# A change to a kernel

A Trainium2 kernel in raw Bass. Each change is traced through the code before it is run; then its result is given, and at the end why.

## The inputs

The reference program's inputs, by name, type and shape:

~~~text
L0_attn_x: float32 [8, 512, 128]
L0_attn_params: float32 [16, 36]
L0_attn_Wv: float32 [128, 128]
L0_attn_bv: float32 [128]
L0_attn_Wo: float32 [128, 128]
L0_attn_bo: float32 [128]
L0_ffn_ln1_w: float32 [2, 128]
L0_ffn_ln1_b: float32 [2, 128]
L0_ffn_ln2_w: float32 [2, 128]
L0_ffn_ln2_b: float32 [2, 128]
L0_ffn_wq: float32 [2, 128, 128]
L0_ffn_wk: float32 [2, 128, 128]
L0_ffn_wv: float32 [2, 128, 128]
L0_ffn_wo: float32 [2, 128, 128]
L0_ffn_bq: float32 [2, 128]
L0_ffn_bk: float32 [2, 128]
L0_ffn_bv: float32 [2, 128]
L0_ffn_bo: float32 [2, 128]
L0_ffn_gate_w: float32 [2, 128, 8]
L0_ffn_gate_b: float32 [2, 8]
L0_ffn_e_w1: float32 [2, 8, 128, 512]
L0_ffn_e_b1: float32 [2, 8, 512]
L0_ffn_e_w2: float32 [2, 8, 512, 128]
L0_ffn_e_b2: float32 [2, 8, 128]
L0_c: float32 [8, 128]
L0_wmod: float32 [128, 768]
~~~

## The kernel

This version passes the check below. Parts that the changes do not touch are left out, as marked.

~~~python
from contextlib import ExitStack
import concourse.bass as bass
from concourse import mybir
F32 = mybir.dt.float32
BF16 = mybir.dt.bfloat16
U32 = mybir.dt.uint32
I32 = mybir.dt.int32
ALU = mybir.AluOpType
ACT = mybir.ActivationFunctionType
AX_X = mybir.AxisListType.X
P = 128
EPS = 1e-5
# ... lines 13 to 21 stand in the diff
        return
    eng.wait_ge(sem, value)
def adaln_block(nc, x_in, params, Wv, bv, Wo, bo, ln1_w, ln1_b, ln2_w, ln2_b, wq, wk, wv, wo, bq, bk, bv2, bo2,
                gate_w, gate_b, e_w1, e_b1, e_w2, e_b2, c_in, wmod, out):
    NB, S, D = x_in.shape
    H = params.shape[0]
    HD = D // H
    TC = S // P
    E = gate_w.shape[2]
    FF = e_w1.shape[3]
    FC = FF // P
    L = gate_w.shape[0]
    HG = 4
    G = H // HG
# ... lines 36 to 42 stand in the diff
    K_PARTS = (0, 1, 2, 0, 1, 0)
    NPROD = len(Q_PARTS)
    KROWS = NPROD * HD
    SHIFT_ROW = 64 + KROWS
    STACK_DMAS = NPROD * 2
    SHIFT_DMAS = 4
    with ExitStack() as ctx:
        def sb(name, shape, dt=F32):
            return ctx.enter_context(nc.sbuf_tensor(name, shape, dt))
# ... lines 52 to 57 left out
        ident = sb("ident", [P, P])
        identb = sb("identb", [P, P], BF16)
        mask_q = sb("mask_q", [P, P], BF16)
        mask_k = sb("mask_k", [P, P], BF16)
        head_sel = sb("head_sel", [P, 36])
        ones8 = sb("ones8", [E, P])
        blockdiag = sb("blockdiag", [P, H])
# ... lines 65 to 75 stand in the diff
        wk_sb = sb("wk_sb", [P, L, P])
        wv_sb = sb("wv_sb", [P, L, P])
        wo_sb = sb("wo_sb", [P, L, P])
        w_outer = sb("w_outer", [P, 2, P])
        wo_gated = sb("wo_gated", [P, P])
        tril_rows = sb("tril_rows", [P, HD])
        tril_block = sb("tril_block", [P, P])
        w1_sb = sb("w1_sb", [P, E, FF])
        w2_sb = sb("w2_sb", [P, E, FC, P])
# ... lines 85 to 104 left out
        Vt = [sb(f"Vt{n}", [P, TC, H, 32]) for n in range(2)]
# ... lines 106 to 116 left out
        shift_tok = [sb(f"shift_tok{n}", [P, TC, 2, HG], BF16) for n in range(2)]
        shift = [sb(f"shift{n}", [2 * HG, S], BF16) for n in range(2)]
        av_sb = [sb(f"av_sb{n}", [P, S]) for n in range(2)]
        recip = sb("recip", [P, TC, HG])
        y_sb = sb("y_sb", [P, TC, P])
        yT = sb("yT", [P, S])
        bias_gated = sb("bias_gated", [P, P])
# ... lines 124 to 127 left out
        hid = [work[:, n * FC:(n + 1) * FC, :] for n in range(2)]
# ... lines 129 to 151 left out
        b1_slot = [sb(f"b1_slot{n}", [P, FC]) for n in range(NSLOT)]
        b2_slot = [Vt[0][:, 0, 4 * n:4 * n + 4, :].rearrange("p h d -> p (h d)") for n in range(NSLOT)]
        hT_all = stacks[:, 0:2].rearrange("p a b s -> p (a b s)").bitcast(F32)
        q_dram = nc.dram_tensor("q_parts_dram", [P, 3, S], BF16, kind="Internal").ap()
        k_dram = nc.dram_tensor("k_parts_dram", [P, 3, S], BF16, kind="Internal").ap()
        banks = [psum(f"bank{n}") for n in range(8)]
        SA = banks[0:2]
        ST = banks[2:5]
        AV = banks[5]
# ... lines 161 to 167 stand in the diff
        DVE_SETUP = DVE_MODROW + 1
        s_ld = sem("small_loaded")
        s_x0 = sem("x_first_loaded")
        s_x = sem("x_loaded")
        s_w = sem("expert_weights_loaded")
        s_pool0 = sem("pool_setup_chain")
        s_const = sem("constants_built")
# ... lines 175 to 180 left out
        def attention_names(tag, more=()):
            names = ("stats_done", "rstd_chain", "xn_ready", "xT_ready", "hT_ready", "q_proj", "k_proj", "v_proj",
                     "qf_ready", "q_copied", "kf_ready", "k_copied", "q_split_chain", "k_split_chain", "q_split",
                     "k_split", "q_stacked", "k_stacked", "q_spilled", "k_spilled", "v_ready", "scores_q", "max_done", "max_T", "shift_half",
                     "shift_split", "shift_copied", "shift_rows0", "shift_rows1", "scores_k", "exp_done", "av_done", "av_copied", "heads_sel",
                     "recip_done", "y_ready", "yT_done", "yT_copied", "out_proj", "bias_added", "residual_done",
                     "mv_chain") + more
# ... lines 188 to 199 stand in the diff
            "gap_ready", "gap_exp", "gate_chain", "combine_ready", "combine_T", "combineT_copied", "b2_ready",
            "b2_added", "hidden", "gelu_done", "expert_out", "accumulated")}
        seq = {n: sem(f"s_{n}") for n in (
            "mv_chain", "aggregated", "rstd_chain", "rstd_ready", "xn_ready", "xT_ready", "hT_ready", "logits_ready", "gate_chain",
            "gap_ready", "gap_exp", "both_ready", "both_B", "picked", "loaded0", "loaded1", "loaded2", "loaded3", "hidden", "gelu_done", "expert_out",
            "b2_added", "accumulated", "gated", "added", "stored")}
        seq_loaded = [seq["loaded0"], seq["loaded1"], seq["loaded2"], seq["loaded3"]]
# ... lines 207 to 209 left out
        def tokens(stream, b, c=None):
            if c is None:
                return stream[:, bass.ds(b * S, S)].rearrange("p (c d) -> p c d", c=TC)
            return stream[:, bass.ds(b * S + c * P, P)]
        def batches(eng, ph, body):
            n = ph.first_batch
# ... lines 216 to 221 left out
        def second_pass(i, q, prev, cur, k, lag):
            if k < lag:
                return i - 1, 1 - q, k + STEPS - lag, prev
            return i, q, k - lag, cur
        def first_width(ph, c):
            return (c + 1) * P if ph.causal else S
        def second_low(ph, c):
            return c * P if ph.causal else 0
        block = ctx.enter_context(nc.Block())
        @block.sync
        def _(sp):
            def load(dst, src, **kw):
                sp.dma_start(dst, src, **kw).then_inc(s_ld, 16)
# ... lines 235 to 238 left out
            load(cond[:, :], c_in)
            load(wmod_sb[:, :], wmod)
            load(w_raw[:, 0, :], Wv)
            load(w_raw[:, 1, :], Wo)
            sp.wait_ge(s_const, 1)
            for r in range(HD):
                load(tril_rows[r::HD, 0:r + 1],
# ... lines 246 to 257 stand in the diff
            load(wk_sb[:, :, :], wk.rearrange("l d e -> d l e"))
            load(wv_sb[:, :, :], wv.rearrange("l d e -> d l e"))
            load(wo_sb[:, :, :], wo.rearrange("l d e -> d l e"))
            load(b2_sb[:, :], e_b2[0])
            for b in range(1, NB):
                load_x(b, s_x)
            sp.dma_start(w1_sb[:, :, :], e_w1[0].rearrange("e d f -> d e f")).then_inc(s_w, 16)
            sp.dma_start(w2_sb[:, :, :, :], e_w2[0].rearrange("e (f p) d -> p e f d", p=P)).then_inc(s_w, 16)
            def stack(ph, b, dst, dram, order, spilled, done):
# ... lines 267 to 269 left out
                heads = dram.rearrange("(p a d) r n -> a r d p n", a=2, d=HD)
                for a in range(2):
                    for r, part in enumerate(order):
                        sp.dma_start(dst[a][64 * a + HD * r:64 * a + HD * (r + 1), :, :], heads[a, part]).then_inc(done, 16)
# ... lines 274 to 276 left out
            def spill_k(ph, b):
                if ph.own_k:
                    sp.wait_ge(ph.s["k_split"], b + 1)
                    sp.dma_start(k_dram, k_parts[:, :, :]).then_inc(ph.s["k_spilled"], 16)
            def stack_q(ph, b, q):
                stack(ph, b, Qs[q], q_dram, Q_PARTS, ph.s["q_spilled"], ph.s["q_stacked"])
            def stack_k(ph, b, q):
                if ph.own_k:
                    stack(ph, b, [Ks[q]] * 2, k_dram, K_PARTS, ph.s["k_spilled"], ph.s["k_stacked"])
                else:
                    stack(ph, b, [Ks[q]] * 2, q_dram, K_PARTS, ph.s["q_spilled"], ph.s["k_stacked"])
            def shift_rows(ph, b, q, g):
                sp.wait_ge(ph.s["shift_copied"], b * G + g + 1)
                sp.sem_inc(s_own_sp, 1)
                for n in range(HG):
                    sp.dma_start(Qs[q][n % 2][SHIFT_ROW:SHIFT_ROW + 2, 2 * g + n // 2, :], shift[g % 2][n::HG, :]).then_inc(rows_shifted(ph, g), 16)
            def attention(ph):
                n = ph.first_batch
                spill_q(ph, n)
                spill_k(ph, n)
                stack_q(ph, n, 0)
                stack_k(ph, n, 0)
                def body(i, q, prev, cur, nxt):
                    if prev:
                        shift_rows(ph, i - 1, 1 - q, 3)
                    if cur:
# ... lines 303 to 316 stand in the diff
            attention(layer[1])
            sp.wait_ge(seq["picked"], 1)
            def fill_slots(j):
                for slot in range(NSLOT):
                    n = j * NSLOT + slot
                    sp.sem_inc(s_own_sp, 1)
                    e = sp.value_load(seq_idx[0:1, bass.ds(n, 1)], min_val=0, max_val=E - 1)
                    wait(sp, seq["accumulated"], n - NSLOT + 1)
                    sp.wait_ge(seq["picked"], 1)
                    for dst, src in (
                        (w1_slot[slot], e_w1[1, bass.ds(e, 1), :, :].rearrange("o d f -> (o d) f")),
                        (w2_slot[slot], e_w2[1, bass.ds(e, 1), :, :].rearrange("o (f p) d -> p (o f) d", p=P)),
                        (b1_slot[slot][:, :], cols[:, bass.ds(e * FC + (B1 + E * FC), FC)]),
                        (b2_slot[slot], e_b2[1, bass.ds(e, 1), :].rearrange("o d -> (o d)").partition_broadcast(P)),
# ... lines 331 to 336 left out
        def _(pool):
# ... lines 338 to 351 left out
            select(blockdiag[:, :], [[-HD, H]], ALU.is_ge, 0.0, 0, 1)
            select(blockdiag[:, :], [[HD, H]], ALU.is_ge, 0.0, HD - 1, -1)
# ... lines 354 to 357 left out
            select(head_sel[:, 0:32].rearrange("p (j d) -> p j d", j=HG), [[-32, HG], [-1, HD]], ALU.not_equal, 1.0, 0, 1)
            select(head_sel[:, 32:36], [[-32, HG]], ALU.not_equal, 1.0, -HD, 1)
# ... lines 360 to 362 left out
            pool.memset(rstd2[:, :], 0.0).then_inc(outer.s["tail_done"], 1)
# ... lines 364 to 367 left out
            def wait(eng, sem_, value):
                if isinstance(value, int):
                    if value > 0:
                        eng.wait_ge(sem_, value)
                    return
                eng.wait_ge(sem_, value)
                eng.sem_inc(s_own_pool, 1)
            def normalise(dst, src, mv, s_stats, s_chain, done, ve, rs, n):
                wait(pool, s_stats, n + 1)
                pool.tensor_scalar(ve[:, :], mv[:, :, 1], EPS, None, ALU.add).then_inc(s_chain, 1)
                wait(pool, s_chain, n * 3 + 1)
                pool.tensor_tensor(rs[:, :], ve[:, :], minus_half[:, 0:TC], ALU.pow).then_inc(s_chain, 1)
                pool.tensor_tensor(dst, src, mv[:, :, 0:1].to_broadcast([P, TC, P]), ALU.subtract).then_inc(s_chain, 1)
                wait(pool, s_chain, n * 3 + 3)
                pool.tensor_tensor(dst, dst, rs[:, :].unsqueeze(2).to_broadcast([P, TC, P]), ALU.mult).then_inc(done, 1)
# ... lines 383 to 390 left out
            def attention(ph):
                s = ph.s
                def prep(b):
                    wait(pool, s["xT_ready"], b)
                    normalise(xn[:, :, :], tokens(ph.stream, b - ph.first_batch), mean_var, s["stats_done"], s["rstd_chain"],
                              s["xn_ready"], var_eps, rstd, b)
                def bias(b, q):
                    wait(pool, s["xn_ready"], b + 1)
# ... lines 399 to 410 stand in the diff
                    wait(pool, s["out_proj"], b)
                    pool.tensor_tensor(wo_gated[:, :].unsqueeze(1), w_outer[:, 1, :].unsqueeze(1),
                                       modB[:, bass.ds(b, 1), 0, :], ALU.mult).then_inc(s["wo_gated"], 1)
                def tail(b):
                    t = tokens(yr, b)
                    normalise(t, tokens(xr, b), mean_var2, s["stats2_done"], s["tail_chain"], s["tail_normed"], var_eps2, rstd2, b)
                    wait(pool, s["tail_normed"], b + 1)
                    pool.tensor_tensor(t, t, modB[:, bass.ds(b, 1), 2, :].to_broadcast([P, TC, P]), ALU.mult)\
                        .then_inc(s["tail_scaled"], 1)
                    wait(pool, s["tail_scaled"], b + 1)
                    pool.tensor_tensor(t, t, modB[:, bass.ds(b, 1), 1, :].to_broadcast([P, TC, P]), ALU.add)\
                        .then_inc(s["tail_done"], 1)
                def splits(b):
                    split(q_f, q_parts, s["qf_ready"], s["q_copied"], s["q_split_chain"], s["q_split"], b)
                    if ph.own_k:
                        split(k_f, k_parts, s["kf_ready"], s["k_copied"], s["k_split_chain"], s["k_split"], b)
                prep(ph.first_batch)
                splits(ph.first_batch)
                def body(i, q, prev, cur, nxt):
                    if nxt:
                        prep(i + 1)
                    if cur:
                        bias(i, q)
                    if nxt:
                        splits(i + 1)
                    if prev and ph is outer:
                        tail(i - 1)
                    if cur and ph is outer:
                        gate_wo(i)
                batches(pool, ph, body)
            attention(outer)
            wait(pool, outer.s["residual_done"], NB)
# ... lines 443 to 460 left out
            pool.tensor_scalar(ve_all[:, :], mv_all[:, :, 1], EPS, None, ALU.add).then_inc(seq["rstd_chain"], 1)
# ... lines 462 to 465 left out
            def finish(b):
                wait(pool, seq["accumulated"], b * 2 + 2)
                t = tokens(yr, b)
                pool.tensor_tensor(t, t, modB[:, bass.ds(b, 1), 3, :].to_broadcast([P, TC, P]), ALU.mult)\
# ... lines 470 to 473 left out
                pool.tensor_tensor(o, t, tokens(xr, b), ALU.add).then_inc(seq["added"], 1)
# ... lines 475 to 481 left out
        def _(act):
            act.wait_ge(s_ld, ALL_SMALL)
            act.activation(cond_a[:, :], cond[:, :], ACT.Exp, scale=-1.0).then_inc(s_act0, 1)
            for n in range(2):
                act.wait_ge(s_pe0, 3 + n)
                act.activation(w_outer[:, n, :], (MA, MB)[n][:, 0:P], ACT.Copy).then_inc(s_act0, 1)
            for b in range(NB):
                act.wait_ge(s_pe0, 7 + b)
                act.activation(modB[:, b, :, :].rearrange("p a d -> p (a d)"), (MA, MB)[b % 2][:, :], ACT.Copy)\
                    .then_inc(s_act0, 1)
            def attention(ph):
                s = ph.s
                def copy_hT(b):
                    act.wait_ge(s["xT_ready"], b + 1)
                    wait(act, s["v_proj"], b)
                    if ph is outer:
                        sc = mod_cols[:, 1, bass.ds(b, 1)]
                        bi = mod_cols[:, 0, bass.ds(b, 1)]
                    else:
                        sc, bi = ph.hw, ph.hb
                    act.activation(hT[:, :], MB[:, :], ACT.Identity, bias=bi, scale=sc).then_inc(s["hT_ready"], 1)
                def copy_proj(b, bank, full, parts, bias, s_proj, s_full, s_high, s_split, done):
# ... lines 504 to 507 left out
                    kw = {} if bias is None else {"bias": bias}
                    fn = ACT.Copy if bias is None else ACT.Identity
                    act.activation(full[:, :], bank[:, :], fn, **kw).then_inc(s_full, 1)
                    act.activation(parts[:, 0, :], bank[:, :], fn, **kw).then_inc(s_high, 1)
                def copy_q(b):
                    done = [(s["q_stacked"], 16 * STACK_DMAS)] + ([] if ph.own_k else [(s["k_stacked"], 16 * STACK_DMAS)])
                    copy_proj(b, MA, q_f, q_parts, ph.bq, s["q_proj"], s["qf_ready"], s["q_copied"], s["q_split"], done)
                def copy_k(b):
                    copy_proj(b, MB, k_f, k_parts, ph.bk, s["k_proj"], s["kf_ready"], s["k_copied"], s["k_split"],
                              [(s["k_stacked"], 16 * STACK_DMAS)])
                def exp(b, step, n):
                    u = step * HG + n
                    act.wait_ge(s["scores_k"], b * UNITS + u + 1)
                    wait(act, s["av_done"], b * STEPS + step - 1)
                    w = S - second_low(ph, step % TC)
                    act.activation(probs[u % NPB][:, 0:w], ST[u % 3][:, 0:w], ACT.Exp, scale=SCALE).then_inc(s["exp_done"], 1)
                def copy_av(b, g):
# ... lines 525 to 537 stand in the diff
                        if on:
                            for n in range(HG):
                                exp(b, step, n)
                        b, _, step, on = second_pass(i, q, prev, cur, k, LAG + 1)
                        if on and step % TC == TC - 1:
                            copy_av(b, step // TC)
                        if k == 2 and nxt:
                            copy_hT(i + 1)
                        if k == 3 and nxt:
# ... lines 547 to 553 stand in the diff
            act.wait_ge(outer.s["residual_done"], NB)
            attention(layer[0])
            act.wait_ge(layer[0].s["residual_done"], NB)
            def tok_hT(b):
                act.wait_ge(tok["xT_ready"], b + 1)
                wait(act, tok["hidden"], b * E * FC)
                act.activation(hT[:, :], MA[:, :], ACT.Identity, bias=cols[:, LN2B:LN2B + 1],
                               scale=cols[:, LN2W:LN2W + 1]).then_inc(tok["hT_ready"], 1)
            def tok_experts(b):
                for e in range(E):
                    for f in range(FC):
                        u = e * FC + f
                        act.wait_ge(tok["hidden"], b * (E * FC) + u + 1)
                        if f == 0:
                            wait(act, tok["expert_out"], b * E + e - 1)
                        act.activation(hid[e % 2][:, f, :], HB[f][:, :], ACT.Gelu,
                                       bias=cols[:, B1 + u:B1 + u + 1]).then_inc(tok["gelu_done"], 1)
# ... lines 571 to 580 left out
            for b in range(NB):
                act.wait_ge(seq["xT_ready"], b + 1)
                act.activation(hT_all[:, b * S:(b + 1) * S], (MA, MB)[b % 2][:, :], ACT.Identity, bias=cols[:, LN2B + 1:LN2B + 2],
                               scale=cols[:, LN2W + 1:LN2W + 2], accum_out=hsum[:, b:b + 1]).then_inc(seq["hT_ready"], 1)
            def seq_experts(j):
                for slot in range(NSLOT):
# ... lines 587 to 589 left out
                    for f in range(FC):
                        act.wait_ge(seq["hidden"], n * FC + f + 1)
                        act.activation(hid[slot % 2][:, f, :], HB[f][:, :], ACT.Gelu,
                                       bias=b1_slot[slot][:, f:f + 1]).then_inc(seq["gelu_done"], 1)
# ... lines 594 to 597 left out
        def _(dve):
# ... lines 599 to 603 left out
            for t in Vt:
                link(dve.memset(t[:], 0.0))
                link(dve.memset(t[:, :, :, HD:HD + 1], 1.0))
# ... lines 607 to 609 left out
            dve.wait_ge(s_ld, ALL_SMALL)
            dve.wait_ge(s_act0, 1)
            link(dve.tensor_scalar(cond_b[:, :], cond_a[:, :], 1.0, None, ALU.add))
# ... lines 613 to 616 left out
            link(dve.tensor_tensor(tril_block[:, :].rearrange("p (h j) -> p h j", h=H),
                                   tril_rows[:, :].unsqueeze(1).to_broadcast([P, H, HD]),
                                   blockdiag[:, :].unsqueeze(2).to_broadcast([P, H, HD]), ALU.mult))
            dve.wait_ge(s_pe0, 1)
            link(dve.tensor_copy(condT[:, :], MA[:, 0:NB]))
            assert chain[0] == DVE_CONDT
            dve.wait_ge(s_pe0, 2)
            link(dve.tensor_copy(cols[:, :], MB[:, 0:NROW]))
            dve.wait_ge(s_pe0, 5)
            link(dve.tensor_copy(mod_cols[:, 0, :], MA[:, 256:256 + NB]))
            link(dve.tensor_scalar(mod_cols[:, 1, :], MA[:, 256 + NB:256 + 2 * NB], 1.0, None, ALU.add))
            dve.wait_ge(s_pe0, 6)
            link(dve.tensor_copy(mod_row[:, 1:3, :].rearrange("b a d -> b (a d)"), MB[0:NB, P:3 * P]))
            for n in range(2):
                src = MB[0:NB, 0:P] if n == 0 else MB[0:NB, 3 * P:4 * P]
# ... lines 632 to 636 left out
            link(dve.tensor_scalar(mod_row[:, 2, :], mod_row[:, 2, :], 1.0, None, ALU.add))
# ... lines 638 to 644 left out
            def statistics(stream, b, st, mv, s_chain, done, n):
                if not (isinstance(n, int) and n == 0):
                    settled(done, n)
                for c in range(TC):
                    ins = dve.bn_stats(st[:, c, :], tokens(stream, b, c))
# ... lines 650 to 654 left out
            def attention(ph):
                s = ph.s
                def stats_of(b):
                    if ph is outer:
# ... lines 659 to 663 left out
                    statistics(ph.stream, b - ph.first_batch, stats, mean_var, s["mv_chain"], s["stats_done"], b)
                def maxima(i, k, n):
                    v = k * HG + n
                    dve.wait_ge(s["scores_q"], i * UNITS + v + 1)
                    if v % 16 == 0:
                        wait(dve, s["shift_split"], i * G + k // TC - G + 1)
                    w = first_width(ph, k % TC)
                    dve.tensor_reduce(row_max[:, v:v + 1], SA[v % 2][:, 0:w], AX_X, ALU.max).then_inc(s["max_done"], 1)
                def split_max(b, g):
                    m = b * G + g
                    dve.wait_ge(s["max_done"], b * UNITS + 16 * (g + 1))
                    wait(dve, s["max_T"], m - 1)
                    t = shift_tok[g % 2]
                    rm = row_max[:, 16 * g:16 * g + 16].rearrange("p (c h) -> p c h", h=HG)
                    dve.tensor_scalar(t[:, :, 0, :], rm, -1.0, None, ALU.mult).then_inc(s["shift_half"], 1)
                    dve.wait_ge(s["shift_half"], m + 1)
                    dve.scalar_tensor_tensor(t[:, :, 1, :], rm, -1.0, t[:, :, 0, :], ALU.mult, ALU.subtract)\
                        .then_inc(s["shift_split"], 1)
                def copy_shift(b, g):
# ... lines 683 to 695 stand in the diff
                    dve.reciprocal(recip[:, :, :], m[:, :, 32:36]).then_inc(s["recip_done"], 1)
                    dve.wait_ge(s["recip_done"], b * G + g + 1)
                    if g == 0:
                        wait(dve, s["yT_done"], b)
                    dve.tensor_tensor(y_sb[:, :, 32 * g:32 * g + 32].rearrange("p c (h d) -> p c h d", d=HD),
                                      m[:, :, 0:32].rearrange("p c (h d) -> p c h d", d=HD),
                                      recip[:, :, :].unsqueeze(3).to_broadcast([P, TC, HG, HD]), ALU.mult)\
                        .then_inc(s["y_ready"], 1)
                def residual(b):
                    dve.wait_ge(s["out_proj"], b + 1)
                    dve.wait_ge(s["bias_added"], b + 1)
                    t = tokens(ph.stream, b - ph.first_batch)
                    dve.tensor_tensor(t, MA[:, :].rearrange("p (c d) -> p c d", c=TC), t, ALU.add)\
                        .then_inc(s["residual_done"], 1)
                def tail_stats(b):
                    dve.wait_ge(s["residual_done"], b + 1)
# ... lines 712 to 747 stand in the diff
            attention(layer[0])
            dve.wait_ge(layer[0].s["residual_done"], NB)
            def top_two(lg, t8, ti, tif, gp, s_chain, n0, rows_, nc_):
                dve.sem_inc(s_own_dve, 1)
                for c in range(nc_):
                    dve.max(t8[0:rows_, c, :], lg[0:rows_, c, :]).then_inc(s_chain, 1)
                settled(s_chain, n0 + nc_)
# ... lines 755 to 760 left out
            def tok_gate_a(b):
                dve.wait_ge(tok["logits_ready"], b + 1)
                lg = logits[:, :, :]
                dve.tensor_tensor(lg, MB[:, 0:TC * E].rearrange("p (c e) -> p c e", c=TC),
                                  gate_bias[:, 0, :].unsqueeze(1).to_broadcast([P, TC, E]), ALU.add)\
# ... lines 766 to 769 left out
            def tok_gate_b(b):
# ... lines 771 to 778 left out
                step(dve.tensor_scalar(denom[:, :], gap_exp[:, :], 1.0, None, ALU.add))
                step(dve.reciprocal(weight[:, :, 0], denom[:, :]))
                step(dve.tensor_tensor(weight[:, :, 1], weight[:, :, 0], gap_exp[:, :], ALU.mult))
                for m in range(2):
                    step(dve.tensor_tensor(pick[m][:, :, :], iota8[:, :].unsqueeze(1).to_broadcast([P, TC, E]),
                                           top_idxf[:, :, m:m + 1].to_broadcast([P, TC, E]), ALU.is_equal))
                    step(dve.tensor_tensor(pick[2 + m][:, :, :], pick[m][:, :, :],
                                           weight[:, :, m:m + 1].to_broadcast([P, TC, E]), ALU.mult))
                wait(dve, tok["combine_T"], b)
                wait(dve, tok["accumulated"], b * E)
                dve.tensor_tensor(combine[:, :, :], pick[2][:, :, :], pick[3][:, :, :], ALU.add)\
                    .then_inc(tok["combine_ready"], 1)
                dve.wait_ge(tok["combine_ready"], b + 1)
            def tok_combineT(b):
                dve.wait_ge(tok["combine_T"], b + 1)
                wait(dve, tok["b2_ready"], b)
                dve.tensor_copy(combineT[:, :], MA[0:E, :]).then_inc(tok["combineT_copied"], 1)
            def tok_b2(b):
# ... lines 797 to 799 left out
                dve.tensor_tensor(t, MB[:, :].rearrange("p (c d) -> p c d", c=TC), t, ALU.add).then_inc(tok["b2_added"], 1)
            def tok_accumulate(b, e):
# ... lines 802 to 806 left out
                for c in range(TC):
                    t = tokens(yr, b, c)
                    ins = dve.scalar_tensor_tensor(t, YB[e % 2][:, c * P:(c + 1) * P], combine[:, c, e:e + 1], t,
                                                   ALU.mult, ALU.add)
                ins.then_inc(tok["accumulated"], 1)
            def tok_body(i, prev, nxt):
                if prev:
# ... lines 814 to 816 left out
                for e in range(1, E):
                    tok_accumulate(i, e - 1)
                    if e == 1 and nxt:
# ... lines 820 to 822 left out
                if nxt:
# ... lines 824 to 849 left out
            dve.scalar_tensor_tensor(logits[0:NB, 0, :], MA[0:NB, 0:E], 1.0 / S, gate_bias[0:NB, 1, :], ALU.mult, ALU.add)\
# ... lines 851 to 859 left out
            dve.tensor_scalar(denom[0:NB, 0:1], gap_exp[0:NB, 0:1], 1.0, None, ALU.add).then_inc(seq["gate_chain"], 1)
# ... lines 861 to 866 left out
            for m, src in enumerate((weight, top_idxf)):
                dve.tensor_tensor(seq_both[:, m, :, :], src[0:NB, 0, :].unsqueeze(1).to_broadcast([NB, NB, 2]),
                                  ident[0:NB, 0:NB].unsqueeze(2).to_broadcast([NB, NB, 2]), ALU.mult).then_inc(seq["both_ready"], 1)
            dve.wait_ge(seq["both_B"], 1)
            dve.tensor_copy(seq_idx[0:1, :], MB[0:1, 2 * NB:4 * NB]).then_inc(seq["picked"], 1)
            dve.tensor_copy(seqB[:, :], MB[:, 0:2 * NB]).then_inc(seq["gate_chain"], 1)
            dve.wait_ge(seq["gate_chain"], 8)
            def seq_apply(j):
                for slot in range(NSLOT):
# ... lines 876 to 880 left out
                    for c in range(TC):
                        t = tokens(yr, b, c)
                        ins = dve.scalar_tensor_tensor(t, b2_slot[slot][:, :], w, t, ALU.mult, ALU.add)
# ... lines 884 to 886 left out
                    for c in range(TC):
                        t = tokens(yr, b, c)
                        ins = dve.scalar_tensor_tensor(t, YB[slot % 2][:, c * P:(c + 1) * P], w, t, ALU.mult, ALU.add)
# ... lines 890 to 894 left out
        def _(pe):
            pe.wait_ge(s_ld, ALL_SMALL)
            pe.wait_ge(s_const, 2)
            pe.wait_ge(s_dve0, DVE_SILU)
            pe.transpose(MA[:, 0:NB], cond_b[:, :], ident[0:NB, 0:NB]).then_inc(s_pe0, 1)
            pe.transpose(MB[:, 0:NROW], rows[:, :], ident[0:NROW, 0:NROW]).then_inc(s_pe0, 1)
            pe.wait_ge(s_dve0, DVE_CONDT)
            pe.transpose(MA[:, 0:P], w_raw[:, 0, :], ident[:, :]).then_inc(s_pe0, 1)
            pe.wait_ge(s_dve0, DVE_CONDT + 1)
            pe.transpose(MB[:, 0:P], w_raw[:, 1, :], ident[:, :]).then_inc(s_pe0, 1)
            pe.wait_ge(s_act0, 2)
            for m in range(2):
                ins = pe.matmul(MA[:, 256 + m * NB:256 + (m + 1) * NB], wmod_sb[:, m * P:(m + 1) * P], condT[:, :],
# ... lines 908 to 910 left out
            pe.matmul(MB[0:NB, :], condT[:, :], wmod_sb[:, 2 * P:6 * P], start=True, stop=True).then_inc(s_pe0, 1)
            pe.wait_ge(s_dve0, DVE_MODROW)
            for b in range(NB):
                if b >= 2:
                    pe.wait_ge(s_act0, 3 + b - 1)
                pe.matmul((MA, MB)[b % 2][:, :], batch_row[:, b, :], mod_row[:, :, :].rearrange("b a d -> b (a d)"),
# ... lines 917 to 922 left out
            def attention(ph):
                s = ph.s
                freed = {}
                def take(bank):
                    wait(pe, *freed[bank])
                def max_T(b, g):
                    take("A")
                    pe.wait_ge(s["shift_split"], b * G + g + 1)
                    for c in range(TC):
                        ins = pe.transpose(MA[:, :].bitcast(BF16)[0:2 * HG, c * P:(c + 1) * P],
                                           shift_tok[g % 2][:, c, :, :].rearrange("p a h -> p (a h)"), identb[:, :])
                    ins.then_inc(s["max_T"], 1)
                    freed["A"] = (s["shift_copied"], b * G + g + 1)
                def normed_T(b):
                    take("B")
                    pe.wait_ge(s["xn_ready"], b + 1)
                    transposed(MB, xn).then_inc(s["xT_ready"], 1)
                    freed["B"] = (s["hT_ready"], b + 1)
                def project_q(b):
                    take("A")
                    pe.wait_ge(s["hT_ready"], b + 1)
                    pe.matmul(MA[:, :], ph.wq, hT[:, :], start=True, stop=True).then_inc(s["q_proj"], 1)
                    freed["A"] = (s["q_copied"], b + 1)
                def project_k(b):
                    take("B")
                    pe.wait_ge(s["hT_ready"], b + 1)
                    pe.matmul(MB[:, :], ph.wk, hT[:, :], start=True, stop=True).then_inc(s["k_proj"], 1)
                    freed["B"] = (s["k_copied"], b + 1)
                def project_v(b):
                    take("A")
                    pe.wait_ge(s["hT_ready"], b + 1)
                    for c in range(TC):
                        ins = pe.matmul(MA[:, c * P:(c + 1) * P], hT[:, c * P:(c + 1) * P], ph.wv, start=True, stop=True)
                    ins.then_inc(s["v_proj"], 1)
                    freed["A"] = (s["v_ready"], b + 1)
                def select_heads(b, g):
                    take("B")
                    pe.wait_ge(s["av_copied"], b * G + g + 1)
                    for c in range(TC):
                        ins = pe.matmul(MB[:, c * 36:(c + 1) * 36], av_sb[g % 2][:, c * P:(c + 1) * P], head_sel[:, :],
                                        start=True, stop=True)
                    ins.then_inc(s["heads_sel"], 1)
                    freed["B"] = (s["y_ready"], b * G + g + 1)
                def heads_T(b):
                    take("B")
                    pe.wait_ge(s["y_ready"], b * G + G)
                    transposed(MB, y_sb).then_inc(s["yT_done"], 1)
                    freed["B"] = (s["yT_copied"], b + 1)
                def project_out(b, q):
                    take("A")
                    pe.wait_ge(s["yT_copied"], b + 1)
                    if ph is outer:
# ... lines 975 to 978 left out
                    for c in range(TC):
                        ins = pe.matmul(MA[:, c * P:(c + 1) * P], yT[:, c * P:(c + 1) * P], w, start=True, stop=True)
                    ins.then_inc(s["out_proj"], 1)
                    freed["A"] = (s["residual_done"], b + 1)
                def first(i, q, k, n):
                    g, c = k // TC, k % TC
                    v, h = k * HG + n, g * HG + n
# ... lines 986 to 990 left out
                    ins = pe.matmul(SA[v % 2][:, 0:w], Qs[q][h % 2][0:SHIFT_ROW, h // 2, c * P:(c + 1) * P],
                                    Ks[q][0:SHIFT_ROW, h // 2, 0:w], start=True, stop=not ph.causal)
                    if ph.causal:
                        ins = pe.matmul(SA[v % 2][:, w - P:w], identb[:, :], mask_q[:, :], start=False, stop=True)
                    ins.then_inc(s["scores_q"], 1)
                def second(b, q, step, n):
                    g, c = step // TC, step % TC
                    u, h = step * HG + n, g * HG + n
                    lo = second_low(ph, c)
                    if c == 0 and n == 0:
                        pe.wait_ge(rows_shifted(ph, g), (b * (G // 2) + g // 2 + 1) * (16 * SHIFT_DMAS))
                    wait(pe, s["exp_done"], b * UNITS + u - 2 if u else b * UNITS)
                    ins = pe.matmul(ST[u % 3][:, 0:S - lo], Ks[q][:, h // 2, c * P:(c + 1) * P],
                                    Qs[q][h % 2][:, h // 2, lo:S], start=True, stop=not ph.causal)
                    if ph.causal:
                        ins = pe.matmul(ST[u % 3][:, 0:P], identb[:, :], mask_k[:, :], start=False, stop=True)
                    ins.then_inc(s["scores_k"], 1)
                def weigh(b, q, step):
                    g, c = step // TC, step % TC
                    lo = second_low(ph, c)
                    pe.wait_ge(s["exp_done"], b * UNITS + (step + 1) * HG)
                    if step == 0:
                        pe.wait_ge(s["v_ready"], b + 1)
                    if c == 0:
                        wait(pe, s["av_copied"], b * G + g)
                    for n in range(HG):
                        ins = pe.matmul(AV[32 * n:32 * n + 32, lo:S], Vt[q][:, c, g * HG + n, :],
                                        probs[(step * HG + n) % NPB][:, 0:S - lo], start=(c == 0), stop=(c == TC - 1))
                    ins.then_inc(s["av_done"], 1)
                freed["A"] = freed["B"] = (None, 0)
                normed_T(ph.first_batch)
                project_q(ph.first_batch)
                if ph.own_k:
                    project_k(ph.first_batch)
                project_v(ph.first_batch)
# ... lines 1026 to 1032 stand in the diff
                        for n in range(HG):
                            if on2:
                                second(b2, q2, step2, n)
                            if cur:
                                first(i, q, k, n)
                            if n == 1:
                                if on3:
                                    weigh(b3, q3, step3)
                                if k == 0 and prev:
                                    max_T(i - 1, G - 1)
                                elif k and k % TC == 0 and cur:
                                    max_T(i, k // TC - 1)
                        if k == 2 and nxt:
# ... lines 1046 to 1067 stand in the diff
            attention(layer[0])
            pe.wait_ge(layer[0].s["residual_done"], NB)
            pe.wait_ge(s_w, 32)
            def tok_normed_T(b):
                pe.wait_ge(tok["xn_ready"], b + 1)
                wait(pe, tok["combineT_copied"], b)
                transposed(MA, xn).then_inc(tok["xT_ready"], 1)
            def tok_logits(b):
                pe.wait_ge(tok["hT_ready"], b + 1)
                wait(pe, tok["b2_added"], b)
                for c in range(TC):
                    ins = pe.matmul(MB[:, c * E:(c + 1) * E], hT[:, c * P:(c + 1) * P], gate_sb[:, 0, :],
                                    start=True, stop=True)
                ins.then_inc(tok["logits_ready"], 1)
            def expert_up(sems, n, w1, x):
                for f in range(FC):
                    wait(pe, sems["gelu_done"], n * FC + f - FC + 1)
                    pe.matmul(HB[f][:, :], w1[:, f * P:(f + 1) * P], x, start=True, stop=True).then_inc(sems["hidden"], 1)
            def expert_down(sems, n, par, w2):
                pe.wait_ge(sems["gelu_done"], n * FC + FC)
                wait(pe, sems["accumulated"], n - 1)
                for c in range(TC):
                    for f in range(FC):
                        ins = pe.matmul(YB[par][:, c * P:(c + 1) * P], hid[par][:, f, c * P:(c + 1) * P], w2[:, f, :],
                                        start=(f == 0), stop=(f == FC - 1))
                ins.then_inc(sems["expert_out"], 1)
            def tok_body(i, prev, nxt):
                for e in range(E):
# ... lines 1096 to 1098 left out
                    if e == 1:
                        pe.wait_ge(tok["combine_ready"], i + 1)
                        transposed(MA, combine, rows_=E).then_inc(tok["combine_T"], 1)
                    if e == 2:
                        pe.wait_ge(tok["combineT_copied"], i + 1)
                        pe.wait_ge(tok["logits_copied"], i + 1)
                        for c in range(TC):
                            ins = pe.matmul(MB[:, c * P:(c + 1) * P], combineT[:, c * P:(c + 1) * P], b2_sb[:, :],
                                            start=True, stop=True)
                        ins.then_inc(tok["b2_ready"], 1)
                    if e == E - 1 and nxt:
# ... lines 1110 to 1112 left out
                    elif prev:
                        expert_down(tok, i * E - 1, (E - 1) % 2, w2_sb[:, E - 1, :, :])
                if nxt:
# ... lines 1116 to 1126 left out
            for b in range(NB):
                pe.wait_ge(seq["xn_ready"], b + 1)
                wait(pe, seq["hT_ready"], b - 1)
                transposed((MA, MB)[b % 2], seq_xn[b % 2]).then_inc(seq["xT_ready"], 1)
            pe.wait_ge(seq["hT_ready"], NB)
            pe.matmul(MA[0:NB, 0:E], hsum[:, :], gate_sb[:, 1, :], start=True, stop=True).then_inc(seq["logits_ready"], 1)
            pe.wait_ge(seq["both_ready"], 2)
            pe.matmul(MB[:, 0:4 * NB], ones8[:, :], seq_both[:, :, :, :].rearrange("p m b k -> p (m b k)"),
# ... lines 1135 to 1169 left out
~~~

## The check

Each version is built for the chip and then run in the instruction-level simulator with its race detector on. The run must end, and the outputs must be finite and agree with the reference within bounds. A version can fail by a data race, a semaphore race, a deadlock, NaN or inf, wrong values, a read of memory that it has not written, or a refusal by the build. The simulator fills memory that was never written with NaN and refuses most reads of bytes that still belong to an earlier tile.

## Change 1, to the kernel above

~~~diff
--- before.py
+++ after.py
@@ -13,9 +13,9 @@
 NEG = -1e30
 E_CONST = 2.718281828459045
 class Phase:
-    def __init__(self, s, first_batch, causal, own_k, stream, wq, wk, wv, bq, bk, bvB, hw, hb, n):
+    def __init__(self, s, first_batch, causal, own_k, stream, wq, wk, wv, bq, bk, bv, hw, hb, n):
         self.s, self.first_batch, self.causal, self.own_k, self.stream = s, first_batch, causal, own_k, stream
-        self.wq, self.wk, self.wv, self.bq, self.bk, self.bvB = wq, wk, wv, bq, bk, bvB
+        self.wq, self.wk, self.wv, self.bq, self.bk, self.bv = wq, wk, wv, bq, bk, bv
         self.hw, self.hb, self.n = hw, hb, n
 def wait(eng, sem, value):
     if isinstance(value, int) and value <= 0:
@@ -36,7 +36,8 @@
     PAIRS = H // 2
     STEPS = G * TC
     UNITS = STEPS * HG
-    LAG = 6
+    LAG = 8
+    SEL = 1
     SCALE = float(HD) ** -0.5
     assert D == P and HD == 8 and NB == 8 and STEPS == 16 and E == 8 and L == 2
     Q_PARTS = (0, 0, 0, 1, 1, 2)
@@ -65,11 +66,11 @@
         iota8 = sb("iota8", [P, E])
         minus_half = sb("minus_half", [P, NB * TC])
         e_const = sb("e_const", [P, TC])
-        NROW = 12 + 2 * E * FC
+        NROW = 12 + 2 * E * FC + 1 + L
         rows = sb("rows", [NROW, P])
         cols = sb("cols", [P, NROW])
-        LN1W, LN1B, LN2W, LN2B, BQ, BK, B1 = 0, 2, 4, 6, 8, 10, 12
-        bias_row = sb("bias_row", [P, 6, P])
+        LN1W, LN1B, LN2W, LN2B, BQ, BK, B1, BV = 0, 2, 4, 6, 8, 10, 12, NROW - 1 - L
+        bias_row = sb("bias_row", [P, 1 + L, P])
         gate_bias = sb("gate_bias", [P, L, E])
         gate_sb = sb("gate_sb", [P, L, E])
         wq_sb = sb("wq_sb", [P, L, P])
@@ -161,7 +162,7 @@
         MA, MB = banks[6], banks[7]
         HB = banks[0:4]
         YB = banks[4:6]
-        ALL_SMALL = 16 * (4 + HD + 6 + 1 + 2 + 3 * L + 6)
+        ALL_SMALL = 16 * (4 + HD + 9 + 1 + 2 * L + 6)
         DVE_SILU = 2 * len(Vt) + 2 * len(Ks) + 3
         DVE_CONDT = DVE_SILU + 2
         DVE_MODROW = DVE_CONDT + 13
@@ -188,12 +189,12 @@
             return {n: sem(f"{tag}_{n}") for n in names}
         outer = Phase(attention_names("o", ("wo_gated", "bias_gated", "stats2_done", "tail_chain", "tail_normed",
                                                        "tail_scaled", "tail_done", "mv2_chain")), first_batch=0, causal=False, own_k=False, stream=xr,
-                      wq=tril_block[:, :], wk=None, wv=w_outer[:, 0, :], bq=None, bk=None, bvB=bias_row[:, 0, :],
+                      wq=tril_block[:, :], wk=None, wv=w_outer[:, 0, :], bq=None, bk=None, bv=cols[:, BV:BV + 1],
                       hw=None, hb=None, n=None)
         layer_sems = attention_names("l")
         layer = [Phase(layer_sems, first_batch=n * NB, causal=True, own_k=True, stream=yr,
                        wq=wq_sb[:, n, :], wk=wk_sb[:, n, :], wv=wv_sb[:, n, :],
-                       bq=cols[:, BQ + n:BQ + n + 1], bk=cols[:, BK + n:BK + n + 1], bvB=bias_row[:, 2 + n, :],
+                       bq=cols[:, BQ + n:BQ + n + 1], bk=cols[:, BK + n:BK + n + 1], bv=cols[:, BV + 1 + n:BV + 2 + n],
                        hw=cols[:, LN1W + n:LN1W + n + 1], hb=cols[:, LN1B + n:LN1B + n + 1], n=n) for n in range(2)]
         tok = {n: sem(f"t_{n}") for n in (
             "stats_done", "mv_chain", "rstd_chain", "xn_ready", "xT_ready", "hT_ready", "logits_ready", "logits_copied",
@@ -246,12 +247,12 @@
                      params[:, r * (r + 1) // 2:r * (r + 1) // 2 + r + 1], allow_slow_non_contiguous=(r == 0))
             for n, v in enumerate((ln1_w, ln1_b, ln2_w, ln2_b, bq, bk)):
                 load(rows[2 * n:2 * n + 2, :], v)
-            load(rows[B1:NROW, :], e_b1.rearrange("l e (f p) -> (l e f) p", p=P))
-            load(bias_row[:, 0, :], bv.partition_broadcast(P))
-            load(bias_row[:, 1, :], bo.partition_broadcast(P))
+            load(rows[B1:BV, :], e_b1.rearrange("l e (f p) -> (l e f) p", p=P))
+            load(rows[BV:BV + 1, :], bv.unsqueeze(0))
+            load(rows[BV + 1:NROW, :], bv2)
+            load(bias_row[:, 0, :], bo.partition_broadcast(P))
             for n in range(L):
-                load(bias_row[:, 2 + n, :], bv2[n].partition_broadcast(P))
-                load(bias_row[:, 4 + n, :], bo2[n].partition_broadcast(P))
+                load(bias_row[:, 1 + n, :], bo2[n].partition_broadcast(P))
                 load(gate_bias[:, n, :], gate_b[n].partition_broadcast(P))
             load(gate_sb[:, :, :], gate_w.rearrange("l d e -> d l e"))
             load(wq_sb[:, :, :], wq.rearrange("l d e -> d l e"))
@@ -303,14 +304,15 @@
                         shift_rows(ph, i, q, 0)
                     if nxt:
                         spill_q(ph, i + 1)
-                        stack_q(ph, i + 1, 1 - q)
                         spill_k(ph, i + 1)
                     if cur:
                         shift_rows(ph, i, q, 1)
                     if nxt:
-                        stack_k(ph, i + 1, 1 - q)
+                        stack_q(ph, i + 1, 1 - q)
                     if cur:
                         shift_rows(ph, i, q, 2)
+                    if nxt:
+                        stack_k(ph, i + 1, 1 - q)
                 batches(sp, ph, body)
             attention(outer)
             attention(layer[0])
@@ -399,12 +401,12 @@
                     if ph is outer:
                         ga = modB[:, bass.ds(b, 1), 0, :]
                         wait(pool, s["bias_added"], b)
-                        pool.tensor_tensor(bias_gated[:, :].unsqueeze(1), bias_row[:, 1, :].unsqueeze(1), ga,
+                        pool.tensor_tensor(bias_gated[:, :].unsqueeze(1), bias_row[:, 0, :].unsqueeze(1), ga,
                                            ALU.mult).then_inc(s["bias_gated"], 1)
                         wait(pool, s["bias_gated"], b + 1)
                         row = bias_gated[:, :]
                     else:
-                        row = bias_row[:, 4 + ph.n, :]
+                        row = bias_row[:, 1 + ph.n, :]
                     t = tokens(ph.stream, b - ph.first_batch)
                     pool.tensor_tensor(t, t, row.unsqueeze(1).to_broadcast([P, TC, P]), ALU.add).then_inc(s["bias_added"], 1)
                 def gate_wo(b):
@@ -525,13 +527,19 @@
                     act.wait_ge(s["av_done"], b * STEPS + TC * (g + 1))
                     wait(act, s["heads_sel"], b * G + g - 1)
                     act.activation(av_sb[g % 2][:, :], AV[:, :], ACT.Copy).then_inc(s["av_copied"], 1)
+                def copy_v(b, q):
+                    act.wait_ge(s["v_proj"], b + 1)
+                    wait(act, s["av_done"], (b - 1) * STEPS)
+                    act.activation(Vt[q][:, :, :, 0:HD].rearrange("p c h d -> p (c h) d"),
+                                   MA[:, :].rearrange("p (n d) -> p n d", d=HD), ACT.Copy).then_inc(s["v_ready"], 1)
                 def copy_yT(b):
                     act.wait_ge(s["yT_done"], b + 1)
-                    act.activation(yT[:, :], MB[:, :], ACT.Copy).then_inc(s["yT_copied"], 1)
+                    act.activation(yT[:, :], MB[:, :], ACT.Identity, bias=ph.bv).then_inc(s["yT_copied"], 1)
                 copy_hT(ph.first_batch)
                 copy_q(ph.first_batch)
                 if ph.own_k:
                     copy_k(ph.first_batch)
+                copy_v(ph.first_batch, 0)
                 def body(i, q, prev, cur, nxt):
                     for k in range(STEPS):
                         b, _, step, on = second_pass(i, q, prev, cur, k, LAG)
@@ -547,7 +555,9 @@
                             copy_q(i + 1)
                         if k == 5 and nxt and ph.own_k:
                             copy_k(i + 1)
-                        if k == 8 and prev:
+                        if k == 6 and nxt:
+                            copy_v(i + 1, 1 - q)
+                        if k == LAG + 2 and prev:
                             copy_yT(i - 1)
                 batches(act, ph, body)
             attention(outer)
@@ -683,13 +693,6 @@
                     dve.wait_ge(s["max_T"], b * G + g + 1)
                     wait(dve, rows_shifted(ph, g), (b * (G // 2) + g // 2) * (16 * SHIFT_DMAS))
                     dve.tensor_copy(shift[g % 2][:, :], MA[:, :].bitcast(BF16)[0:2 * HG, 0:S]).then_inc(s["shift_copied"], 1)
-                def values(b, q):
-                    dve.wait_ge(s["v_proj"], b + 1)
-                    wait(dve, s["av_done"], (b - 1) * STEPS)
-                    dve.tensor_tensor(Vt[q][:, :, :, 0:HD].rearrange("p c h d -> p (c h) d"),
-                                      MA[:, :].rearrange("p (n d) -> p n d", d=HD),
-                                      ph.bvB.unsqueeze(1).to_broadcast([P, TC, P]).rearrange("p c (h d) -> p c h d", d=HD),
-                                      ALU.add).then_inc(s["v_ready"], 1)
                 def normalise_heads(b, g):
                     dve.wait_ge(s["heads_sel"], b * G + g + 1)
                     m = MB[:, 0:TC * 36].rearrange("p (c n) -> p c n", c=TC)
@@ -712,36 +715,29 @@
                     wait(dve, s["tail_done"], b + 1)
                     statistics(xr, b, stats2, mean_var2, s["mv2_chain"], s["stats2_done"], b)
                 stats_of(ph.first_batch)
-                values(ph.first_batch, 0)
                 def body(i, q, prev, cur, nxt):
                     for k in range(STEPS):
                         if k == 0 and prev:
                             split_max(i - 1, G - 1)
                         elif k and k % TC == 0 and cur:
                             split_max(i, k // TC - 1)
-                        if cur:
-                            for n in range(HG):
+                        for n in range(HG):
+                            if cur:
                                 maxima(i, k, n)
-                        if k == 0 and prev:
-                            copy_shift(i - 1, G - 1)
-                        elif k and k % TC == 0 and cur:
-                            copy_shift(i, k // TC - 1)
+                            if n == 1 and k == 0 and prev:
+                                copy_shift(i - 1, G - 1)
+                            elif n == 1 and k and k % TC == 0 and cur:
+                                copy_shift(i, k // TC - 1)
                         if k == 0 and nxt:
                             stats_of(i + 1)
-                        if k == 3 and prev:
-                            normalise_heads(i - 1, 2)
-                        if k == 6 and nxt:
-                            values(i + 1, 1 - q)
-                        if k == 7 and prev:
-                            normalise_heads(i - 1, 3)
-                        if k == 9 and prev:
+                        if prev and k % TC == SEL and k <= SEL + 2 * TC:
+                            normalise_heads(i - 1, k // TC + 1)
+                        if k == LAG + 3 and prev:
                             residual(i - 1)
-                        if k == 10 and prev and ph is outer:
+                        if k == LAG + 4 and prev and ph is outer:
                             tail_stats(i - 1)
-                        if k == 11 and cur:
+                        if k == LAG + TC + SEL and cur:
                             normalise_heads(i, 0)
-                        if k == 15 and cur:
-                            normalise_heads(i, 1)
                 batches(dve, ph, body)
             attention(outer)
             dve.wait_ge(outer.s["tail_done"], NB + 1)
@@ -1026,7 +1022,7 @@
                 def body(i, q, prev, cur, nxt):
                     if prev:
                         freed["A"] = (s["shift_copied"], (i - 1) * G + G - 1)
-                        freed["B"] = (s["y_ready"], (i - 1) * G + 2)
+                        freed["B"] = (s["y_ready"], (i - 1) * G + 1)
                     for k in range(STEPS):
                         b2, q2, step2, on2 = second_pass(i, q, prev, cur, k, LAG)
                         b3, q3, step3, on3 = second_pass(i, q, prev, cur, k, LAG + 1)
@@ -1046,22 +1042,18 @@
                             normed_T(i + 1)
                         if k == 3 and nxt:
                             project_q(i + 1)
-                        if k == 3 and prev:
-                            select_heads(i - 1, 2)
+                        if prev and k % TC == SEL and k <= SEL + 2 * TC:
+                            select_heads(i - 1, k // TC + 1)
                         if k == 5 and nxt and ph.own_k:
                             project_k(i + 1)
                         if k == 6 and nxt:
                             project_v(i + 1)
-                        if k == 7 and prev:
-                            select_heads(i - 1, 3)
-                        if k == 8 and prev:
+                        if k == LAG + 2 and prev:
                             heads_T(i - 1)
-                        if k == 9 and prev:
+                        if k == LAG + 3 and prev:
                             project_out(i - 1, 1 - q)
-                        if k == 11 and cur:
+                        if k == LAG + TC + SEL and cur:
                             select_heads(i, 0)
-                        if k == 15 and cur:
-                            select_heads(i, 1)
                 batches(pe, ph, body)
             attention(outer)
             pe.wait_ge(outer.s["residual_done"], NB)
~~~

### Trace

1. Hunks in order.
   - `Phase`: `bvB` becomes `bv`.
   - `LAG` goes from 6 to 8, and `SEL = 1` is new.
   - `rows`/`cols` grow by 1+L, with new index `BV`; `bias_row` shrinks to 1+L.
   - `ALL_SMALL` is recounted.
   - Both Phase constructors pass `bv=cols[...]`.
   - SP loads: `bv` and `bv2` go to `rows`.
   - SP body: `stack_q` and `stack_k` move later.
   - Pool bias: `bias_row` indices change.
   - ACT: new `copy_v` (MA to `Vt`, increments `v_ready`), `copy_yT` adds a bias, `copy_v` is placed at k=6 and `copy_yT` at k=LAG+2.
   - DVE: `values` is removed, `copy_shift` moves after n==1, and the normalise, residual and tail positions change.
   - PE: `freed["B"]` and the positions of `select_heads`, `heads_T` and `project_out` change.

2. Load count. Before the constants wait there are 4 loads, then HD for `tril_rows`. Six norm/bias rows plus `e_b1`, `bv`, `bv2` make 9. `bo` makes 1, `bo2` and `gate_b` make 2L, and the closing six are `gate_sb`, the four weights and `b2_sb`. The total matches `16 * (4 + HD + 9 + 1 + 2 * L + 6)`.

3. Rows. With FC=4 (`HB = banks[0:4]` is indexed by f), NROW = 12+64+3 = 79 and BV = 76. `rows[B1:BV]` holds 64 rows, row 76 holds `bv`, and rows 77 and 78 hold `bv2`. The transpose and `tensor_copy(cols[:, :], MB[:, 0:NROW])` cover all 79, so `cols[:, BV:...]` is written before attention. `bias_row` 0 is `bo` and 1+n is `bo2[n]`; Pool reads 0 and `1 + ph.n`, which agree.

4. Does moving the value bias to `copy_yT` change the values? `y_sb` divides the weighted sum by the `Vt` ones-column sum. The normalised weights add to 1, so a constant per column can be added afterwards. `yT` has D on its partitions, so a [P,1] bias is the right shape for the ACTIVATE. The result is algebraically the same.

5. Could ACT's first write to `Vt` race with the DVE memsets? PE runs `pe.wait_ge(s_dve0, DVE_SILU)` and DVE_SILU counts `2 * len(Vt)` links, so `v_proj` follows the memsets and `copy_v` follows `v_proj`. That is closed. Reading MA on ACT is legal, since the Trainium skill's PSUM page lets ScalarE read PSUM.

6. SP order in body i: shift rows (i-1,3), (i,0), spills of i+1, (i,1), `stack_q`, (i,2), `stack_k`. The rows of (i,1) are copied at k=8 and needed by `second` at k=12. Those of (i,2) are copied at k=12 and needed at k=0 of the next body. The stacks are needed at the next body's k=0. The waits at the head of `stack` are left out; nothing printed contradicts this order.

7. DVE's early `copy_shift`: at k=4 DVE runs `split_max`, then maxima n=0 and n=1, then waits on `max_T`. PE issues `max_T` after `first` n=1, which needs only scores already reduced. No circular wait appears there by itself.

8. Positions with LAG=8. `second` and `exp` run prev step k+8 for k<8. `weigh` and `copy_av` use LAG+1=9: prev step k+7 for k<9. `copy_av` therefore falls at k=12 (g0), then at k=0, 4, 8 of the next body (g1, g2, g3). `select_heads` falls at 13, then 1, 5, 9, each one step later. `heads_T` at 10 needs `y_ready` of g3 from k=9, and `project_out` at 11 needs `yT_copied` from k=10. `freed["B"]` at the body start names y_ready `(i-1)*G+1`, matching the `select_heads(i,0)` at k=13. These agree.

9. `copy_v` at k=6: can its waits be met while ACT stands there? The lines are `act.wait_ge(s["v_proj"], b + 1)` and `wait(act, s["av_done"], (b - 1) * STEPS)`, called as `copy_v(i + 1, 1 - q)`. So b=i+1 and the wait is for `av_done >= i * 16`, meaning that all of batches 0..i-1 are weighed.
   - i=0: the value is 0, and `wait` returns at once.
   - i=1: `copy_v(2, ...)` waits for `av_done >= 16`, so it needs `weigh(0, step 15)`.
   - In general the missing increment is prev step 15.

10. When does PE issue that `weigh`? `return i - 1, 1 - q, k + STEPS - lag, prev` with lag 9 gives 15 at k=8. It waits `pe.wait_ge(s["exp_done"], b * UNITS + (step + 1) * HG)`, which for b=0 is 64, so it needs exps u=60..63 of step 15.

11. When does ACT issue those exps? The first lines of its k loop use lag 8: step k+8 = 15 at k=7. The call `if k == 6 and nxt: copy_v(i + 1, 1 - q)` stands at the end of iteration 6, ahead of iteration 7 in ACT's own stream. The PSUM page of the Trainium skill says the ScalarE queue is strict FIFO, so no later exp can pass the blocked ACTIVATE.

12. State at i=1. By ACT's k=6, exps through step 14 are issued, so `exp_done` reaches 60. PE at k=6 weighs step 13, and at k=7 step 14 (needs `exp_done` 60), if it gets that far. `av_done` thus tops out at 15. At k=7 PE's `second` for u=63 waits `exp_done >= 61`, which ACT cannot give. Even without that wait, `weigh` step 15 at k=8 needs 64. ACT waits for 16 and holds 15; PE waits for an exp behind ACT's wait.

13. Could another engine supply the increment? `av_done` is incremented only by `weigh`, and `exp_done` only by `exp`. Nothing outside the pair breaks the loop. With the old LAG of 6, `weigh` of step 15 fell at k = 15-9 = 6 and its exps at k=5, and the wait sat on DVE, which issues no exps. Now the lag and the engine have both moved while k=6 has stayed.

14. Is the body with both `prev` and `nxt` reached? NB=8, and `copy_yT(i - 1)`, `copy_v(i + 1)` and the other calls rely on middle bodies having all three flags, so i=1 in the outer phase is the first such body.

15. Weighing: the load counts, bias fold, `Vt` initialisation and bank hand-offs close as printed. The wait in `copy_v` closes a cycle between ACT and PE on every schedule, at the second batch of the first attention phase, before any output is stored. The forecast is a hang there.

Verdict before the run: it deadlocks (chance of passing: 3 in 100).

### Result

The version deadlocked.

~~~text
DeadlockException: Deadlock detected!
simulate(): machine quiescent with 9 timeline(s) still parked — deadlock:
  Core 0: PE waits for ACT, ACT waits for PE.
  The program has branches, so an instruction said to be still to come may never run.
  Core 0: PE is stuck at I-11445 (Matmult, kernel.py:999): o_exp_done (Sem142) is 60 and must be >= 61. ACT I-2195 (Activation, kernel.py:525) adds 1 on each pass of its loop, and ACT is stuck in that loop at I-2384; 223 more instructions would add to it.
  Core 0: ACT is stuck at I-2384 (Activation, kernel.py:533): o_av_done (Sem143) is 15 and must be >= 16. PE I-11118 (Matmult, kernel.py:1013) adds 1 on each pass of its loop, and PE is stuck in that loop at I-11445; 56 more instructions would add to it.
  Core 0: PL is stuck at I-1406 (EventSemaphore, just before kernel.py:379): o_stats2_done (Sem156) is 0 and must be >= 1. DVE I-6928 (BNStatsAggregate, kernel.py:663) would add 1, but comes 73 instructions after I-6777, where DVE is stuck; 3 more instructions would add to it.
  Core 0: SP is stuck at I-209 (EventSemaphore, just before kernel.py:293): o_shift_copied (Sem138) is 5 and must be >= 6. DVE I-6586 (TensorCopy, kernel.py:695) adds 1 on each pass of its loop, and DVE is stuck in that loop at I-6777; 12 more 
~~~

## Trying a fix

Steps 9 to 12 found this fault. ACT, parked at kernel.py:533 with o_av_done 15 of 16, is `copy_v(2, ...)` at k=6. PE, parked at kernel.py:999 with o_exp_done 60 of 61, is `second` for u=63. Only ACT's k=7 precedes PE's `max_T` at k=8, which needs `v_ready`.

~~~diff
--- before.py
+++ after.py
@@ -556,5 +556,5 @@
                         if k == 5 and nxt and ph.own_k:
                             copy_k(i + 1)
-                        if k == 6 and nxt:
+                        if k == STEPS - LAG - 1 and nxt:
                             copy_v(i + 1, 1 - q)
                         if k == LAG + 2 and prev:
~~~

At ACT's k=7, step 15's four exps precede `copy_v`. PE can then issue `weigh` for step 15 at k=8, n=1, ahead of the `max_T` whose `take("A")` needs `v_ready`. Its scores before that need only the previous batch's exps. Placing it at k=8 would hang again on u=2. The stack waits and `NPB` are left out, so a fault hidden behind the hang remains possible, but the printed positions agree; passing is likely. Chance of passing: 84 in 100.

The patched version passed the check.

The run confirms that one moved line clears the hang, and no second fault showed; the patched version was not run on a chip. The patch cures the fault and keeps the change, with `copy_v` one iteration later and MA held that much longer. The cause says "Only ACT's k=7 precedes"; a call at the head of k=8, ahead of its exps, would also come in time by the code. The forecast's hang on u=2 holds for a call after them, and was not run.

## Why change 1 failed

The rule comes from the code: an engine that runs its stream in order must not wait for a count that rests on work later in that same stream. Before the change, with the old LAG of 6, step 15's exps fell at k=5 and its `weigh` at k=6, in time for the wait at k=6.

A chip would hang as well: the in-order queues meet waits that cannot be satisfied, which the Trainium skill's debugging page lists as a cause of hangs (not run).

The trace in hindsight. Steps 9 to 12 decided it, and they hold against the message and the code.

Step 3 infers FC=4 from the slice `banks[0:4]`. Steps 5, 6 and 7 rest partly on left-out lines: `link`, the head of `stack`, and the waits in `first`. Step 14 infers the middle bodies because `batches` is mostly unprinted; the message confirms that the i=1 wait was reached. The pass of the patched version supports the load counts and the bias fold, which the hang had kept from being compared with the reference.

To carry over. When a pipeline lag grows, or a wait moves to another engine, recompute at which loop step the awaited count is reached, and check that the wait does not stand ahead of work in the same engine's stream on which the count rests, directly or through another engine.
